# A change to a kernel

A Trainium2 kernel in Tile. Each change is traced through the code before it is run; then its result is given, and at the end why.

## The inputs

From the reference program:

~~~python
kernel_name = 'mk_decoder_postln_d2_seqx_r4_3867a3'
~~~

The reference program's inputs, by name, type and shape:

~~~text
x: float32 [4, 512, 512]
ctx_512: float32 [4, 512, 128]
L0_attn_Wq: float32 [512, 512]
L0_attn_bq: float32 [512]
L0_attn_Wk: float32 [512, 512]
L0_attn_bk: float32 [512]
L0_attn_Wv: float32 [512, 512]
L0_attn_bv: float32 [512]
L0_attn_Wo: float32 [512, 512]
L0_attn_bo: float32 [512]
L0_ffn_w_gate: float32 [2048, 512]
L0_ffn_w_up: float32 [2048, 512]
L0_ffn_w_down: float32 [512, 2048]
L1_attn_Wq: float32 [512, 512]
L1_attn_bq: float32 [512]
L1_attn_Wk: float32 [512, 512]
L1_attn_bk: float32 [512]
L1_attn_Wv: float32 [512, 512]
L1_attn_bv: float32 [512]
L1_attn_Wo: float32 [512, 512]
L1_attn_bo: float32 [512]
L1_xattn_Wq: float32 [128, 128]
L1_xattn_Wk: float32 [128, 128]
L1_xattn_gamma_raw: float32 []
L1_ffn_router_w: float32 [16, 512]
L1_ffn_router_bias: float32 [16]
L1_ffn_Wu: float32 [16, 512, 256]
L1_ffn_Wg: float32 [16, 512, 256]
L1_ffn_Wd: float32 [16, 256, 512]
L1_ffn_Su: float32 [1, 512, 512]
L1_ffn_Sg: float32 [1, 512, 512]
L1_ffn_Sd: float32 [1, 512, 512]
~~~

## The kernel

This version passes the check below. Parts that the changes do not touch are left out, as marked.

~~~python
import math
from contextlib import ExitStack, contextmanager, nullcontext
from itertools import chain, count
import numpy as np
import concourse.bass as bass
import concourse.tile as tile
from concourse import mybir
from concourse.bass import ts
from concourse.masks import make_causal_mask, make_identity
from concourse._compat import with_exitstack
F32 = mybir.dt.float32
BF16 = mybir.dt.bfloat16
# ... lines 13 to 15 left out
AX = mybir.AxisListType
PSUM = bass.MemoryType.PSUM
P = 128
B, S, D = 4, 512, 512
NT = S // P
NK = D // P
NE = 16
# ... lines 23 to 30 left out
SYNC = mybir.DependencyInfo(mybir.DependencyClass.Sync, mybir.DependencyReason.DATA)
@with_exitstack
def decoder_kernel(ctx: ExitStack, tc: tile.TileContext, a: dict, out: bass.AP):
    nc = tc.nc
    V, A, G, T = nc.vector, nc.scalar, nc.gpsimd, nc.tensor
    const = ctx.enter_context(tc.tile_pool(name="const", bufs=1))
    small = ctx.enter_context(tc.tile_pool(name="small", bufs=4))
    ps = {}
    @contextmanager
    def psum(pairs, tps, mms):
        with tc.tile_pool(name="ps_sc", bufs=pairs, space=PSUM) as sc, tc.tile_pool(
            name="ps_tp", bufs=tps, space=PSUM
        ) as tp, tc.tile_pool(name="ps_mm", bufs=mms, space=PSUM) as mm:
            ps.update(sc=sc, tp=tp, mm=mm)
            yield
    def psum_pair():
        return ps["sc"].tile([P, 2, 512], F32, tag="sc", name="sc")
    def psum_tp(dt=F32, n=4):
        return ps["tp"].tile([P, n, P], dt, tag="tp", name="tp")
    def psum_mm():
        return ps["mm"].tile([P, 512], F32, tag="mm", name="mm")
    ident = const.tile([P, P], F32, tag="ident", name="ident")
    make_identity(nc, ident)
    ident16 = const.tile([P, P], BF16, tag="ident16", name="ident16")
    make_identity(nc, ident16)
    mask16 = const.tile([P, P], BF16, tag="mask16", name="mask16")
    make_causal_mask(nc, mask16, NEG)
    eps_t = const.tile([P, 1], F32, tag="eps", name="eps_t")
    G.memset(eps_t, LN_EPS)
    ones = const.tile([P, P], F32, tag="ones", name="ones")
    G.memset(ones, 1.0)
    had = const.tile([P, P], F32, tag="had", name="had")
    nc.sync.dma_start(had, a["hadamard"])
    iota_i = const.tile([P, NE], mybir.dt.int32, tag="iotai", name="iota_i")
    G.iota(iota_i, pattern=[[1, NE]], base=0, channel_multiplier=0)
    iota = const.tile([P, NE], F32, tag="iota", name="iota")
    V.tensor_copy(iota, iota_i)
    thr = const.tile([P, B * NT], F32, tag="thr", name="thr")
    ctx_parts = [tc.dram_tile([P, B * S], BF16, name=f"ctx_part{k}") for k in range(3)]
    keys = [tc.dram_tile([P, 8, B * S], BF16, name=f"keys{k}") for k in range(2)]
    X = []
    for b in range(B):
        xb = const.tile([P, NT, D], F32, tag=f"x{b}", name=f"x{b}")
        X.append(xb)
    def load_x(b):
        nc.sync.dma_start(
            X[b], a["x"][ts(b, S), :].rearrange("(t p) d -> p t d", p=P)
        )
    def layernorm(b, x=None):
        x = X[b] if x is None else x
        st = small.tile([P, NT, 6], F32, tag="bst", name="bst")
        mv = small.tile([P, NT, 2], F32, tag="bmv", name="bmv")
        for i in range(NT):
            V.bn_stats(st[:, i, :], x[:, i, :])
            V.bn_aggr(mv[:, i, :], st[:, i, :])
        sd = small.tile([P, NT], F32, tag="bsd", name="bsd")
        A.activation(sd, mv[:, :, 1], AF.Sqrt, bias=eps_t)
        rs = small.tile([P, NT], F32, tag="brs", name="brs")
        V.reciprocal(rs, sd)
        for i in range(NT):
            V.tensor_scalar(
                x[:, i, :], x[:, i, :], mv[:, i, 0:1], rs[:, i : i + 1],
                ALU.subtract, ALU.mult,
            )
    def transposed(b, dst, scale=None):
        for i in range(NT):
            tp = psum_tp()
            for c in range(NK):
                T.transpose(tp[:, c, :], X[b][:, i, ts(c, P)], ident)
            if i % 2:
                A.activation(dst[:, :, ts(i, P)], tp, AF.Copy, scale=scale or 1.0)
            elif scale is None:
                V.tensor_copy(dst[:, :, ts(i, P)], tp)
            else:
                V.tensor_scalar(dst[:, :, ts(i, P)], tp, scale, None, ALU.mult)
# ... lines 106 to 111 stand in the diff
            w = {}
            bias = {}
            for k in "qkvo":
                if k in "qk":
                    bias[k] = wp.tile([P, NK], F32, tag="b" + k, name=pre + "b" + k)
                    nc.scalar.dma_start(bias[k], a[f"{pre}_attn_b{k}"])
                else:
                    bias[k] = wp.tile([P, D], F32, tag="b" + k, name=pre + "b" + k)
                    nc.scalar.dma_start(
                        bias[k], a[f"{pre}_attn_b{k}"].partition_broadcast(P)
                    )
                w[k] = wp.tile([P, NK, D], F32, tag="w" + k, name=pre + "w" + k)
                nc.scalar.dma_start(
                    w[k], a[f"{pre}_attn_W{k}"].rearrange("(c p) o -> p c o", p=P)
# ... lines 126 to 310 stand in the diff
            def call(*args, **kw):
                ins = op(*args, **kw)
                if last:
                    tc.add_manual_dep(ins.ins, last[0].name, ORDER, reason="in_order")
                last[:] = [ins.ins]
            return call
        return pinned(T.matmul), pinned(T.transpose)
    XD, XG, XP = 16, 8, 8
    KPART = (0, 1, 2, 0, 1, 2, 0, 1)
    def split_context(pool):
        for b in range(B):
            ct = pool.tile([P, S], F32, tag="ct", name="ct")
            nc.sync.dma_start(ct, a["ctxT"][:, ts(b, S)])
            G.tensor_scalar(ct, ct, 0.25, None, ALU.mult)
            for k in range(3):
                c = pool.tile([P, S], BF16, tag=f"ct{k}", name=f"ct{k}")
                G.tensor_copy(c, ct)
                nc.sync.dma_start(ctx_parts[k][:, ts(b, S)], c)
                if k < 2:
                    G.tensor_tensor(ct, ct, c, ALU.subtract)
            yield
        for p, k in enumerate(KPART):
            nc.sync.dma_start(
                keys[0][ts(p, XD)], ctx_parts[k].rearrange("(g d) t -> d g t", d=XD)
            )
        one = pool.tile([P, S], BF16, tag="ct0", name="ct0")
        G.memset(one, 1.0)
        for r in range(P // 32):
            nc.sync.dma_start(
                keys[1][32 * r : 32 * r + XD], ctx_parts[2].rearrange("(g d) t -> d g t", d=XD)
            )
            for b in range(B):
                nc.sync.dma_start(
                    keys[1][32 * r + XD : 32 * (r + 1), :, ts(b, S)],
                    one[:XD].unsqueeze(1).to_broadcast([XD, XG, S]),
                )
        yield
    def cross_attention(background):
        HD, NG, NJ, NP = XD, XG, 4, XP
        multiply, transpose = in_order()
        with tc.tile_pool(name="ck", bufs=1) as kp, tc.tile_pool(
            name="cx", bufs=2
        ) as xp, tc.tile_pool(name="cpt", bufs=3) as pt, tc.tile_pool(
            name="co", bufs=2
        ) as po:
            zero = kp.tile([P, D], F32, tag="zero", name="zero")
            G.memset(zero, 0.0)
            KS, KL, VA, XL = [], [], [], []
            for k in range(2):
                KS.append(kp.tile([P, NG, S], BF16, tag=f"ks{k}", name=f"ks{k}"))
                KL.append(kp.tile([P, NG, S], BF16, tag=f"kl{k}", name=f"kl{k}"))
                t = kp.tile([P, NT, NG, 32], F32, tag=f"va{k}", name=f"va{k}")
                V.memset(t, 1.0)
                VA.append(t)
            for k in range(3):
                t = kp.tile([P, NT, NJ, 32], BF16, tag=f"xl{k}", name=f"xl{k}")
                V.memset(t, 0.0)
                XL.append(t)
            def load(b):
                nc.sync.dma_start(KS[b % 2], keys[0][:, :, ts(b, S)])
                nc.sync.dma_start(KL[b % 2], keys[1][:, :, ts(b, S)])
                cv = xp.tile([P, NT, P], F32, tag="cv", name="cv")
                nc.sync.dma_start(
                    cv, a["ctx"][ts(b, S), :].rearrange("(t p) d -> p t d", p=P)
                )
                G.tensor_copy(
                    VA[b % 2][:, :, :, :HD], cv.rearrange("p t (g e) -> p t g e", e=HD)
                )
            def mine(n):
                b, g = divmod(n, NG)
                return X[b][:, :, g * NJ * HD : (g + 1) * NJ * HD].rearrange(
                    "p i (j e) -> p i j e", e=HD
                )
            XS, QS, QL, NM = {}, {}, {}, {}
            def split(n):
                b, g = divmod(n, NG)
                if g == 0:
                    load(b)
                xs = XS[n] = xp.tile([P, NT, NJ, NP, HD], BF16, tag="xs", name="xs")
                QS[n] = xp.tile([P, NJ, NT, P], BF16, tag="qs", name="qs", bufs=4)
                rest = xp.tile([P, NT, NJ, HD], F32, tag="rest", name="rest")
                src = mine(n)
                for k, (lo, hi) in enumerate(((0, 3), (3, 6), (6, 8))):
                    for p in range(lo, hi):
                        G.tensor_copy(xs[:, :, :, p, :], src if p == lo else xs[:, :, :, lo, :])
                    if k < 2:
                        G.tensor_tensor(rest, src, xs[:, :, :, lo, :], ALU.subtract)
                        src = rest
                G.tensor_copy(XL[n % 3][:, :, :, :HD], xs[:, :, :, NP - 1, :])
            def turn(n, h):
                tp = psum_tp(BF16, 8)
                for k in range(8):
                    j, i = divmod(k, NT)
                    transpose(
                        tp[:, k, :], XS[n][:, i, 2 * h + j].rearrange("p k e -> p (k e)"), ident16
                    )
                A.copy(QS[n][:, 2 * h : 2 * h + 2], tp.rearrange("p (j i) t -> p j i t", i=NT))
            def maxima(n, i, h):
                b, g = divmod(n, NG)
                if i == h == 0:
                    NM[n] = po.tile([P, NT, NJ], F32, tag="nm", name="nm")
                sc = psum_pair()
                for j in range(2):
                    multiply(
                        sc[:, j, :], QS[n][:, 2 * h + j, i, :], KS[b % 2][:, g, :],
                        start=True, stop=True,
                    )
                V.tensor_reduce(
                    NM[n][:, i, 2 * h : 2 * h + 2], sc, AX.X, ALU.max, negate=True
                )
                if i == NT - 1 and h:
                    nm, xl = NM[n], XL[n % 3]
                    V.tensor_copy(xl[:, :, :, HD], nm)
                    V.tensor_tensor(nm, nm, xl[:, :, :, HD], ALU.subtract)
                    V.tensor_copy(xl[:, :, :, HD + 1], nm)
                    V.tensor_tensor(xl[:, :, :, HD + 2], nm, xl[:, :, :, HD + 1], ALU.subtract)
            def least(n):
                tp = psum_tp(BF16)
                for i in range(NT):
                    transpose(
                        tp[:, i, :], XL[n % 3][:, i].rearrange("p j e -> p (j e)"), ident16
                    )
                ql = QL[n] = xp.tile([P, NT * P], BF16, tag="ql", name="ql")
                A.copy(ql, tp.rearrange("p i t -> p (i t)"))
            def softmax(n, kb):
                b, g = divmod(n, NG)
                p = pt.tile([P, NJ, S], F32, tag="p", name="p")
                sc = [psum_pair() for _ in range(NJ // 2)]
                for j in range(NJ):
                    multiply(
                        sc[j // 2][:, j % 2, :], KS[b % 2][:, g, ts(kb, P)],
                        QS[n][:, j].rearrange("p i t -> p (i t)"), start=True, stop=False,
                    )
                for j in range(NJ):
                    rows = slice(32 * j, 32 * (j + 1))
                    multiply(
                        sc[j // 2][:, j % 2, :], KL[b % 2][rows, g, ts(kb, P)], QL[n][rows],
                        start=False, stop=True,
                    )
                for h in range(NJ // 2):
                    A.activation(p[:, 2 * h : 2 * h + 2, :], sc[h], AF.Exp)
                return p
            def values(n, kb, o, p):
                b, g = divmod(n, NG)
                for j in range(NJ):
                    multiply(
                        o[32 * j : 32 * (j + 1), :], VA[b % 2][:, kb, g, :], p[:, j, :],
                        start=(kb == 0), stop=(kb == NT - 1),
                    )
            def finish(n, o):
                b, g = divmod(n, NG)
                oT = po.tile([P, S], F32, tag="oT", name="oT")
                A.copy(oT, o)
                yield
                tp = psum_tp()
                for i in range(NT):
                    transpose(tp[:, i, :], oT[:, ts(i, P)], ident)
                tv = tp.rearrange("p i (j e) -> p i j e", e=32)
                ri = small.tile([P, NT, NJ], F32, tag="ri", name="ri")
                V.reciprocal(ri, tv[:, :, :, HD])
                oc = po.tile([P, NT, NJ, HD], F32, tag="oc", name="oc")
                V.tensor_tensor(
                    oc, tv[:, :, :, :HD],
                    ri.unsqueeze(3).to_broadcast([P, NT, NJ, HD]), ALU.mult,
                )
                G.tensor_tensor(mine(n), oc, mine(n), ALU.add)
                if g == NG - 1:
                    layernorm(b)
            total = B * NG
# ... lines 480 to 484 left out
            for t in range(NT * total + 7):
                (n, i), k, v = divmod(t, NT), t - 5, t - 6
                if n < total:
                    maxima(n, i, 0)
                late, p = p, softmax(*divmod(k, NT)) if 0 <= k < NT * total else None
                if late:
                    if v % NT == 0:
                        o = psum_mm()
                    values(*divmod(v, NT), o, late)
                    if v % NT == NT - 1:
                        end = finish(v // NT, o)
                        next(end)
                if n < total:
                    maxima(n, i, 1)
                if i == 0 and 0 < n <= total:
                    least(n - 1)
                elif i in (1, 2) and n + 1 < total:
                    turn(n + 1, i - 1)
                elif i == 3:
                    next(end, None) if end else None
                    if n + 2 < total:
                        split(n + 2)
                if t > 2 * NT:
                    background()
                if i == 0 and 0 < n <= NS:
                    nc.sync.dma_start(
                        xs[ts(n - 1, LS * P), :].rearrange("(j p) d -> p j d", p=P),
                        zero.unsqueeze(1).to_broadcast([P, LS, D]),
                    )
            next(end, None)
    def ternary(pool, stage, name, rows, cols):
        src = a[name].rearrange("(c p) o -> p c o", p=P)
        nc_, step = rows // P, 1024
        q = pool.tile([P, nc_, cols], BF16, tag=name, name=name + "_q")
        if cols >= step:
            pieces = [(slice(c, c + 1), ts(h, step)) for c in range(nc_) for h in range(cols // step)]
        else:
            k = step // cols
            pieces = [(slice(c, c + k), slice(0, cols)) for c in range(0, nc_, k)]
        def load(p):
            shape = src[:, p[0], p[1]].shape
            w = stage.tile(list(shape), F32, tag="w", name="w")
            nc.sync.dma_start(w, src[:, p[0], p[1]])
            return w
        def steps():
            part = small.tile([P, len(pieces)], F32, tag="wpart", name="wpart")
            for n, p in enumerate(pieces):
                V.tensor_reduce(
                    part[:, n : n + 1], load(p), AX.XY, ALU.add, apply_absolute_value=True
                )
                yield
            tot = small.tile([P, 1], F32, tag="wtot", name="wtot")
            V.tensor_reduce(tot, part, AX.X, ALU.add)
            yield
            ps = psum_tp().rearrange("p n t -> p (n t)")
            T.matmul(ps[:, :1], ones, tot, start=True, stop=True)
            V.tensor_scalar(mean, ps[:, :1], 1.0 / (rows * cols), Q_EPS, ALU.mult, ALU.max)
            inv = small.tile([P, 1], F32, tag="winv", name="winv")
            V.reciprocal(inv, mean)
            for p in pieces:
                w = load(p)
                V.tensor_scalar(w, w, inv, MAGIC, ALU.mult, ALU.add)
                V.tensor_scalar(w, w, MAGIC - 1.0, MAGIC + 1.0, ALU.max, ALU.min)
                A.activation(q[:, p[0], p[1]], w, AF.Copy, bias=-MAGIC)
                yield
        mean = pool.tile([P, 1], F32, tag=name + "m", name=name + "_m")
        return q, mean, steps()
    def ffn0(gate, up, down):
        NC, H = NF // P, NF // 2
        c2 = float(np.float32(1.0 / np.sqrt(NF)))
        with tc.tile_pool(name="fx", bufs=2) as xp, tc.tile_pool(
            name="fh", bufs=3
        ) as hp, tc.tile_pool(name="fy", bufs=3) as yp:
            (wg, mg, _), (wu, mu, _), (wd, md, _) = gate, up, down
            pe, dve, act, pool = ({} for _ in range(4))
# ... lines 560 to 565 left out
            def multiply(*args, **kw):
                then(pe, T.matmul(*args, **kw))
            def transpose(*args):
                then(pe, T.transpose(*args))
            def act_copy(*args):
                then(act, A.copy(*args))
            def act_fn(*args, **kw):
                then(act, A.activation(*args, **kw))
            def g(op, *args):
                then(pool, getattr(G, op)(*args))
            def part(t):
                return X[t // NT][:, t % NT, :]
            state = [{} for _ in range(B * NT)]
            def scales(m, r, c):
                v("tensor_scalar", m, m, c, Q_EPS, ALU.mult, ALU.max)
                v("reciprocal", r, m)
                v("tensor_scalar", r, r, 128.0, c, ALU.mult, ALU.mult)
            def largest(t):
                d = state[t]
                m = small.tile([P, 1], F32, tag="qm", name="qm")
                v("tensor_reduce", m, part(t), AX.X, ALU.max, True)
                d["r"] = small.tile([P, 1], F32, tag="qr", name="qr")
                scales(m, d["r"], 1.0)
                for k, w in (("sg", mg), ("su", mu)):
                    d[k] = small.tile([P, 1], F32, tag=k, name=k)
                    g("tensor_scalar", d[k], m, w, 1.0 / 128.0, ALU.mult, ALU.mult)
            def integers(t):
                d = state[t]
                tq = xp.tile([P, D], F32, tag="t", name="t")
                d["xq"] = xp.tile([P, D], BF16, tag="xq", name="xq")
                v("tensor_scalar", tq, part(t), d["r"], MAGIC, ALU.mult, ALU.add)
                v("tensor_scalar", d["xq"], tq, MAGIC, 127.0, ALU.subtract, ALU.min)
            def turned(t):
                d = state[t]
                tp = psum_tp(BF16)
                for c in range(NK):
                    transpose(tp[:, c, :], d["xq"][:, ts(c, P)], ident16)
                d["xqT"] = xp.tile([P, NK, P], BF16, tag="xqT", name="xqT")
                act_copy(d["xqT"], tp)
            def first(t, f):
# ... lines 606 to 638 left out
            def level(t, n, half, on):
                d = state[t]
                src, dst = (d["y"], d["z"]) if n % 2 == 0 else (d["z"], d["y"])
                src, dst = (
# ... lines 643 to 651 left out
            def largest2(t):
# ... lines 653 to 657 left out
                d["sd"] = small.tile([P, 1], F32, tag="sd", name="sd")
# ... lines 659 to 679 left out
            def residual(t):
                d, x, (b, i) = state[t], part(t), divmod(t, NT)
                v("scalar_tensor_tensor", x, d["pd"], d["sd"], x, ALU.mult, ALU.add)
                if i == 0:
                    d["mv"] = small.tile([P, NT, 2], F32, tag="bmv", name="bmv")
                else:
                    d["mv"] = state[t - 1]["mv"]
                st = small.tile([P, 6], F32, tag="bst1", name="bst1")
                v("bn_stats", st, x)
                v("bn_aggr", d["mv"][:, i, :], st)
                if i == NT - 1:
                    sd = small.tile([P, NT], F32, tag="bsd", name="bsd")
                    act_fn(sd, d["mv"][:, :, 1], AF.Sqrt, bias=eps_t)
                    d["rs"] = sd
            def normalized(t):
                d = state[t]
                rs = small.tile([P, NT], F32, tag="brs", name="brs")
# ... lines 697 to 703 left out
            total = B * NT
            def at(q, behind, work, *args):
# ... lines 706 to 745 left out
        def tile(self, b, i):
            if self.b != b:
                self.b = b
                cT = self.pool.tile([P, S], F32, tag="scT", name="scT")
                nc.sync.dma_start(cT, a["ctxT"][:, ts(b, S)])
                self.qk = []
                for k in range(2):
                    ps = psum_tp().rearrange("p n t -> p (n t)")
                    T.matmul(ps, self.w[k], cT, start=True, stop=True)
                    t = self.pool.tile([P, S], F32, tag=f"sqk{k}", name=f"sqk{k}")
                    V.tensor_copy(t, ps)
                    self.qk.append(t)
            ps = psum_tp().rearrange("p n t -> p (n t)")
            T.matmul(ps, self.qk[0][:, ts(i, P)], self.qk[1], start=True, stop=True)
            s = self.pool.tile([P, S], F32, tag="sim", name="sim")
            A.activation(s, ps, AF.Copy, scale=float(np.float32(1.0 / (math.sqrt(32.0) * 4))))
            return s
# ... lines 763 to 797 left out
    NBP = NS * LS
    def experts(xs, ys):
        with tc.tile_pool(name="mx", bufs=1) as xp:
# ... lines 801 to 816 left out
            G.affine_select(
                lower, ones16, pattern=[[1, P]], compare_op=ALU.is_gt, fill=0.0,
                base=0, channel_multiplier=-1,
# ... lines 820 to 827 left out
            xT = []
            def route(b):
                pr = psum_mm()
# ... lines 831 to 841 left out
                nm = small.tile([P, NT], F32, tag="rm", name="rm")
# ... lines 843 to 874 left out
            def shared(b, acc):
                for half in range(2):
                    h = xp.tile([P, F // P, S], F32, tag="sh", name="sh", bufs=2)
                    for f in range(F // P):
                        col = ts(half * (F // P) + f, P)
                        pp = psum_pair()
# ... lines 881 to 889 left out
                    for k in range(NT // 2):
                        po = psum_pair()
# ... lines 892 to 902 left out
            with tc.tile_pool(name="sims3", bufs=1) as sp, tc.tile_pool(name="adj", bufs=2) as ap:
# ... lines 904 to 909 left out
                rest = sp.tile([P, 1], F32, tag="rest", name="rest")
# ... lines 911 to 941 left out
            first = xp.tile([P, NE], F32, tag="first", name="first")
            V.tensor_tensor(first, end, nb, ALU.subtract)
            V.tensor_scalar(first, first, float(P), None, ALU.mult)
            row = xp.tile([P, TT, NE], F32, tag="row", name="row")
# ... lines 946 to 968 left out
            new = xp.tile([1, NBP], F32, tag="new", name="new")
# ... lines 970 to 985 left out
            with tc.tile_pool(name="mw", bufs=1) as wp, tc.tile_pool(name="mh", bufs=3) as hp:
# ... lines 987 to 989 left out
                for k in range(LS):
                    for s in range(NS):
# ... lines 992 to 1010 left out
                        for e in sent:
                            tc.add_manual_dep(d.ins, e.ins.name, SYNC, reason="all rows are there")
# ... lines 1013 to 1017 left out
                        pp = psum_pair()
# ... lines 1019 to 1058 left out
    def selecting(batches, pool, before=()):
# ... lines 1060 to 1064 left out
    with tc.tile_pool(name="sims", bufs=1) as mp:
        selection, background = selecting((0, 1), mp, split_context(mp))
# ... lines 1067 to 1070 left out
    with tc.tile_pool(name="tern", bufs=1) as qp:
        with tc.tile_pool(name="tst", bufs=2) as sp, psum(3, 1, 1):
# ... lines 1073 to 1084 left out
    with tc.tile_pool(name="sims2", bufs=1) as mp:
        selection, background = selecting((2, 3), mp)
# ... lines 1087 to 1092 left out
def _laid_out(i):
# ... lines 1094 to 1097 left out
    for n in ("L0_attn", "L1_attn"):
        for k in "qkvo":
            m[f"{n}_W{k}"] = c(i[f"{n}_W{k}"].T)
            bias = i[f"{n}_b{k}"]
# ... lines 1102 to 1132 left out
~~~

## The check

Each version is built for the chip and then run in the instruction-level simulator with its race detector on. The run must end, and the outputs must be finite and agree with the reference within bounds. A version can fail by a data race, a semaphore race, a deadlock, NaN or inf, wrong values, a read of memory that it has not written, or a refusal by the build. The simulator fills memory that was never written with NaN and refuses most reads of bytes that still belong to an earlier tile. Tile gives a tile its slot at its first write; tiles of one tag take their slots in the order in which the code first writes them, while other ready work may be reordered; a deadlock over slots is found when the kernel is built.

## Change 1, to the kernel above

~~~diff
--- before.py
+++ after.py
@@ -106,6 +106,7 @@
     def self_attention(pre, first, background=lambda: None):
         HD, NG, NJ = 32, 4, 4
         scale = 1.0 / math.sqrt(HD)
+        multiply, transpose = T.matmul, T.transpose
         with tc.tile_pool(name=pre + "w", bufs=1) as wp, tc.tile_pool(
             name=pre + "qkv", bufs=2
         ) as qp, tc.tile_pool(name=pre + "o", bufs=2) as po:
@@ -126,185 +127,255 @@
                 )
             pick = wp.tile([P, NJ, P], BF16, tag="pick", name="pick")
             G.memset(pick, 0.0)
+            spread = wp.tile([P, P], BF16, tag="spread", name="spread")
+            G.memset(spread, 0.0)
             for r in range(NJ):
                 G.memset(pick[32 * r : 32 * r + 3, r, :], 1.0)
+                G.memset(spread[32 * r : 32 * r + 6, 32 * r : 32 * (r + 1)], 1.0)
+                G.memset(spread[32 * r : 32 * r + 3, 32 * r : 32 * (r + 1)], 0.0)
+            mask2 = wp.tile([P, 4 * P], BF16, tag="mask2", name="mask2")
+            G.memset(mask2, 0.0)
+            for k in (2, 3):
+                G.tensor_copy(mask2[:, ts(k, P)], mask16)
             PM = []
             VA = []
             for k in range(2):
                 t = wp.tile([P, NT, NJ, 32], BF16, tag=f"pm{k}", name=f"pm{k}")
                 G.memset(t, 0.0)
                 PM.append(t)
-                t = wp.tile([P, NT, 4 * NG, 2 * HD], F32, tag=f"va{k}", name=f"va{k}")
-                G.memset(t, 1.0)
+                t = wp.tile([P, NT, 4 * NG, HD], F32, tag=f"va{k}", name=f"va{k}")
                 VA.append(t)
-            def project(b):
-                xt = wp.tile([P, NK, S], F32, tag="xt", name="xt")
+            XT, Q, K, ST, SUM, NM, O = {}, {}, {}, {}, {}, {}, {}
+            def load(b):
+                XT[b] = qp.tile([P, NK, S], F32, tag="xt", name="xt")
                 if first:
                     nc.sync.dma_start(
-                        xt, a["xT"][:, ts(b, S)].rearrange("(c p) t -> p c t", p=P)
+                        XT[b], a["xT"][:, ts(b, S)].rearrange("(c p) t -> p c t", p=P)
                     )
                     load_x(b)
-                else:
-                    transposed(b, xt)
-                G.tensor_tensor(
-                    X[b], X[b], bias["o"].unsqueeze(1).to_broadcast([P, NT, D]), ALU.add
-                )
-                qT = qp.tile([P, NK, S], F32, tag="qT", name="qT")
-                kT = qp.tile([P, NK, S], F32, tag="kT", name="kT")
-                va = VA[b % 2]
-                for f in range(NK):
-                    pp = psum_pair()
-                    for j, k in enumerate("qk"):
-                        for c in range(NK):
-                            T.matmul(
-                                pp[:, j, :], w[k][:, c, ts(f, P)], xt[:, c, :],
-                                start=(c == 0), stop=(c == NK - 1),
-                            )
-                    V.tensor_scalar(
-                        qT[:, f, :], pp[:, 0, :], bias["q"][:, f : f + 1], scale,
-                        ALU.add, ALU.mult,
-                    )
-                    A.activation(
-                        kT[:, f, :], pp[:, 1, :], AF.Identity, bias=bias["k"][:, f : f + 1]
-                    )
-                    pv = psum_mm()
+            def turned(b, i):
+                if not first:
+                    tp = psum_tp()
                     for c in range(NK):
-                        T.matmul(
-                            pv, xt[:, c, ts(f, P)], w["v"][:, c, :],
+                        transpose(tp[:, c, :], X[b][:, i, ts(c, P)], ident)
+                    A.copy(XT[b][:, :, ts(i, P)], tp)
+                G.tensor_tensor(X[b][:, i, :], X[b][:, i, :], bias["o"], ALU.add)
+            def project(b, f, k):
+                xt = XT[b]
+                if k == "q" and f == 0:
+                    Q[b] = qp.tile([P, NK, S], F32, tag="qT", name="qT")
+                    K[b] = qp.tile([P, NK, S], F32, tag="kT", name="kT")
+                pp = psum_mm()
+                for c in range(NK):
+                    if k == "v":
+                        multiply(
+                            pp, xt[:, c, ts(f, P)], w[k][:, c, :],
                             start=(c == 0), stop=(c == NK - 1),
                         )
+                    else:
+                        multiply(
+                            pp, w[k][:, c, ts(f, P)], xt[:, c, :],
+                            start=(c == 0), stop=(c == NK - 1),
+                        )
+                if k == "q":
+                    V.tensor_scalar(
+                        Q[b][:, f, :], pp, bias["q"][:, f : f + 1], scale, ALU.add, ALU.mult
+                    )
+                elif k == "k":
+                    A.activation(K[b][:, f, :], pp, AF.Identity, bias=bias["k"][:, f : f + 1])
+                else:
                     V.tensor_tensor(
-                        va[:, f, :, :HD], pv.rearrange("p (h e) -> p h e", e=HD),
+                        VA[b % 2][:, f], pp.rearrange("p (h e) -> p h e", e=HD),
                         bias["v"].rearrange("p (h e) -> p h e", e=HD), ALU.add,
                     )
-                    yield qT, kT, va
-            def maxima(g, i, qkv, nm):
-                qT, kT, _ = qkv
-                n = (i + 1) * P
-                sc = [psum_pair() for _ in range(NJ // 2)]
+            def maxima(n, i):
+                b, g = divmod(n, NG)
+                if n not in ST:
+                    ST[n] = po.tile([P, NT, 2, NJ], F32, tag="st", name="st")
+                    SUM[n] = po.tile([P, NT, NJ], F32, tag="sum", name="sum")
+                st = ST[n]
+                m = i + 1
+                if i > 1:
+                    sc = [psum_pair() for _ in range(NJ // 2)]
+                    at = [sc[r // 2][:, r % 2, : m * P] for r in range(NJ)]
+                elif i == 1:
+                    sc = psum_pair().rearrange("p b (s j e) -> p b s j e", s=2, e=P)
+                    at = [sc[:, r // 2, :, r % 2, :] for r in range(NJ)]
+                    for h in range(2):
+                        multiply(
+                            sc[:, h].rearrange("p s j e -> p (s j e)"), ident16, mask2,
+                            start=True, stop=False,
+                        )
+                else:
+                    sc = psum_pair()[:, 0, :].rearrange("p (j e) -> p j e", e=P)
+                    at = [sc[:, r, :] for r in range(NJ)]
+                    multiply(
+                        sc, ident16, mask16.unsqueeze(1).to_broadcast([P, NJ, P]),
+                        start=True, stop=False,
+                    )
                 for r in range(NJ):
                     rows = slice(HD * r, HD * (r + 1))
-                    T.matmul(
-                        sc[r // 2][:, r % 2, :n], qT[rows, g, ts(i, P)], kT[rows, g, :n],
-                        start=True, stop=False,
-                    )
+                    keys_ = K[b][rows, g, : m * P]
+                    if i == 1:
+                        keys_ = keys_.rearrange("d (s e) -> d s e", e=P)
+                    multiply(
+                        at[r], Q[b][rows, g, ts(i, P)], keys_, start=(i > 1), stop=(i < 2)
+                    )
+                if i > 1:
+                    for r in range(NJ):
+                        multiply(at[r][:, i * P :], ident16, mask16, start=False, stop=True)
+                    for h in range(NJ // 2):
+                        V.tensor_reduce(
+                            st[:, i, 0, 2 * h : 2 * h + 2], sc[h][:, :, : m * P], AX.X, ALU.max,
+                            negate=True,
+                        )
+                elif i == 1:
+                    V.tensor_reduce(
+                        st[:, i, 0, :].rearrange("p (b j) -> p b j", j=2),
+                        sc.rearrange("p b s j e -> p b j s e"), AX.XY, ALU.max, negate=True,
+                    )
+                else:
+                    V.tensor_reduce(st[:, i, 0, :], sc, AX.X, ALU.max, negate=True)
                 for r in range(NJ):
-                    T.matmul(
-                        sc[r // 2][:, r % 2, n - P : n], ident16, mask16,
-                        start=False, stop=True,
-                    )
-                for h in range(NJ // 2):
-                    V.tensor_reduce(
-                        nm[:, i, 2 * h : 2 * h + 2], sc[h][:, :, :n], AX.X, ALU.max, negate=True
-                    )
-            def parts(g, nm):
-                pm = PM[g % 2]
-                rest = po.tile([P, NT, NJ], F32, tag="rest", name="rest")
-                V.tensor_copy(pm[:, :, :, 0], nm)
-                V.tensor_tensor(rest, nm, pm[:, :, :, 0], ALU.subtract)
-                V.tensor_copy(pm[:, :, :, 1], rest)
-                V.tensor_tensor(pm[:, :, :, 2], rest, pm[:, :, :, 1], ALU.subtract)
+                    e = po.tile([P, m * P], BF16, tag="e", name="e")
+                    A.activation(
+                        e if i != 1 else e.rearrange("p (s e) -> p s e", e=P), at[r], AF.Exp,
+                        bias=st[:, i, 0, r : r + 1], accum_out=SUM[n][:, i, r : r + 1],
+                    )
+            def parts(n):
+                st, pm = ST[n], PM[n % 2]
+                V.reciprocal(st[:, :, 1, :], SUM[n])
+                to = [
+                    pm[:, :, :, k : k + 6].rearrange("p i j (k c) -> p i k j c", c=3)[..., 0]
+                    for k in range(3)
+                ]
+                rest = po.tile([P, NT, 2, NJ], F32, tag="rest", name="rest")
+                V.tensor_copy(to[0], st)
+                V.tensor_tensor(rest, st, to[0], ALU.subtract)
+                V.tensor_copy(to[1], rest)
+                V.tensor_tensor(to[2], rest, to[1], ALU.subtract)
+            def least(n):
                 tp = psum_tp(BF16)
                 for i in range(NT):
-                    T.transpose(tp[:, i, :], pm[:, i].rearrange("p j e -> p (j e)"), ident16)
-                nmT = po.tile([P, S], BF16, tag="nmT", name="nmT")
-                A.copy(nmT, tp.rearrange("p i t -> p (i t)"))
-                return nmT
-            def softmax(g, kb, qkv, nmT):
-                qT, kT, _ = qkv
+                    transpose(
+                        tp[:, i, :], PM[n % 2][:, i].rearrange("p j e -> p (j e)"), ident16
+                    )
+                NM[n] = po.tile([P, S], BF16, tag="nmT", name="nmT")
+                A.copy(NM[n], tp.rearrange("p i t -> p (i t)"))
+            PR = {}
+            def softmax(n, kb):
+                b, g = divmod(n, NG)
                 q = slice(kb * P, S)
-                n = S - kb * P
-                p = po.tile([P, NJ, n], F32, tag=f"p{kb}", name=f"p{kb}", bufs=1)
-                sc = [psum_pair() for _ in range(NJ // 2)]
+                m = S - kb * P
+                p = PR[kb] = po.tile([P, NJ, m], F32, tag=f"p{kb}", name=f"p{kb}", bufs=1)
+                per = 512 // m if m < 384 else 1
+                banks = NJ // per
+                sc = [psum_pair() for _ in range(-(-banks // 2))]
+                at = [
+                    sc[(r // per) // 2][:, (r // per) % 2, (r % per) * m : (r % per + 1) * m]
+                    for r in range(NJ)
+                ]
+                for r in range(NJ):
+                    multiply(
+                        at[r], pick[:, r, :], NM[n][:, q], start=(r % per == 0), stop=False
+                    )
                 for r in range(NJ):
                     rows = slice(HD * r, HD * (r + 1))
-                    T.matmul(
-                        sc[r // 2][:, r % 2, :n], kT[rows, g, ts(kb, P)], qT[rows, g, q],
-                        start=True, stop=False,
-                    )
-                for r in range(NJ):
-                    T.matmul(
-                        sc[r // 2][:, r % 2, :n], pick[:, r, :], nmT[:, q],
-                        start=False, stop=False,
-                    )
-                for r in range(NJ):
-                    T.matmul(sc[r // 2][:, r % 2, :P], mask16, ident16, start=False, stop=True)
-                for h in range(NJ // 2):
-                    A.activation(p[:, 2 * h : 2 * h + 2, :], sc[h][:, :, :n], AF.Exp)
-                return p
-            def values(g, o, pr, va, kbs):
-                for kb in kbs:
+                    multiply(
+                        at[r], K[b][rows, g, ts(kb, P)], Q[b][rows, g, q], start=False, stop=True
+                    )
+                for h, pair in enumerate(sc):
+                    each = NJ // len(sc)
+                    heads = p[:, each * h : each * (h + 1), :]
+                    if per == 1:
+                        A.activation(heads, pair[:, :, :m], AF.Exp)
+                    else:
+                        src = pair[:, : banks, :]
+                        A.activation(
+                            heads.rearrange("p (b j) e -> p b (j e)", j=per), src, AF.Exp
+                        )
+                    G.affine_select(
+                        heads[:, :, :P], heads[:, :, :P], pattern=[[0, each], [1, P]],
+                        compare_op=ALU.is_ge, fill=0.0, base=0, channel_multiplier=-1,
+                    )
+            def values(n):
+                b, g = divmod(n, NG)
+                o = psum_pair()
+                for kb in range(NT):
                     for j in range(NJ):
-                        cols = slice(64 * (j % 2), 64 * (j % 2 + 1))
-                        T.matmul(
-                            o[cols, j // 2, kb * P :], va[:, kb, NJ * g + j, :], pr[kb][:, j, :],
-                            start=(kb == 0), stop=(kb == NT - 1),
+                        multiply(
+                            o[HD * j : HD * (j + 1), 0, kb * P :], VA[b % 2][:, kb, NJ * g + j, :],
+                            PR[kb][:, j, :], start=(kb == 0), stop=(kb == NT - 1),
                         )
-                    background()
-            def finish(g, oT, oc):
-                for h in range(2):
-                    tp = psum_tp()
-                    for i in range(NT):
-                        T.transpose(tp[:, i, :], oT[:, h, ts(i, P)], ident)
-                    tv = tp.rearrange("p i (j e) -> p i j e", e=2 * HD)
-                    ri = small.tile([P, NT, 2], F32, tag="ri", name="ri")
-                    V.reciprocal(ri, tv[:, :, :, HD])
-                    f = (NJ * g + 2 * h) * HD
-                    V.tensor_tensor(
-                        oc[:, :, f : f + 2 * HD].rearrange("p i (j e) -> p i j e", e=HD),
-                        tv[:, :, :, :HD], ri.unsqueeze(3).to_broadcast([P, NT, 2, HD]), ALU.mult,
-                    )
-            def output(b, oc):
+                multiply(o[:, 1, :], spread, NM[n], start=True, stop=True)
+                if g == 0:
+                    O[b] = po.tile([P, NG, S], F32, tag="oT", name="oT")
+                u = po.tile([P, S], F32, tag="u", name="u")
+                A.copy(u, o[:, 0, :])
+                V.tensor_tensor(O[b][:, g, :], u, o[:, 1, :], ALU.mult)
+            def output(b):
+                x = X[b]
+                st = small.tile([P, NT, 6], F32, tag="bst", name="bst")
+                mv = small.tile([P, NT, 2], F32, tag="bmv", name="bmv")
                 for i in range(NT):
-                    tp = psum_tp()
-                    for c in range(NK):
-                        T.transpose(tp[:, c, :], oc[:, i, ts(c, P)], ident)
-                    ocT = po.tile([P, NK, P], F32, tag="ocT", name="ocT")
-                    A.copy(ocT, tp)
                     pw = psum_mm()
                     for c in range(NK):
-                        T.matmul(
-                            pw, ocT[:, c, :], w["o"][:, c, :],
+                        multiply(
+                            pw, O[b][:, c, ts(i, P)], w["o"][:, c, :],
                             start=(c == 0), stop=(c == NK - 1),
                         )
-                    V.tensor_tensor(X[b][:, i, :], pw, X[b][:, i, :], ALU.add)
-                layernorm(b)
+                    V.tensor_tensor(x[:, i, :], pw, x[:, i, :], ALU.add)
+                    V.bn_stats(st[:, i, :], x[:, i, :])
+                    V.bn_aggr(mv[:, i, :], st[:, i, :])
+                    if i < NT - 1:
+                        yield
+                sd = small.tile([P, NT], F32, tag="bsd", name="bsd")
+                A.activation(sd, mv[:, :, 1], AF.Sqrt, bias=eps_t)
+                rs = small.tile([P, NT], F32, tag="brs", name="brs")
+                V.reciprocal(rs, sd)
+                for i in range(NT):
+                    V.tensor_scalar(
+                        x[:, i, :], x[:, i, :], mv[:, i, 0:1], rs[:, i : i + 1],
+                        ALU.subtract, ALU.mult,
+                    )
+                    yield
             total = B * NG
-            for qkv in project(0):
+            load(0)
+            for i in range(NT):
+                turned(0, i)
+            for f in range(NK):
+                for k in "qkv":
+                    project(0, f, k)
+            late = iter(())
+            for t in range(NT * total + 6):
+                n, m = divmod(t, NT)
+                k = t - 5
+                if n < total:
+                    maxima(n, NT - 1 - m)
+                if m == 0 and 0 < n <= total:
+                    least(n - 1)
+                if 0 <= k < NT * total:
+                    softmax(k // NT, (2, 1, 0, 3)[k % NT])
+                if m == 1 and n > 1:
+                    values(n - 2)
+                if m == NT - 1 and n < total:
+                    parts(n)
+                b = (t - 2) // (NT * NG) + 1
+                if b < B and t >= 2:
+                    u = (t - 2) % (NT * NG)
+                    if u == 0:
+                        load(b)
+                    if u < NT:
+                        turned(b, u)
+                b, u = (t - 6) // (NT * NG) + 1, (t - 6) % (NT * NG)
+                if b < B and t >= 6 and u % NT < 3:
+                    project(b, u // NT, "qkv"[u % NT])
+                next(late, None)
+                if m == 1 and n > 1 and (n - 2) % NG == NG - 1:
+                    late = output((n - 2) // NG)
+                background()
+            for _ in late:
                 pass
-            new, old, nmT, oT, oc = qkv, None, None, None, None
-            for n in range(total + 1):
-                b, g = divmod(n, NG)
-                if g == 0 and n < total:
-                    new = qkv
-                    coming = project(b + 1) if b + 1 < B else iter(())
-                pr = []
-                nm = po.tile([P, NT, NJ], F32, tag="nm", name="nm")
-                for i in range(NT):
-                    if n < total:
-                        maxima(g, i, new, nm)
-                    if n:
-                        pr.append(softmax((n - 1) % NG, i, old, nmT))
-                    if i == 1 and oT is not None:
-                        if n % NG == 2:
-                            oc = po.tile([P, NT, D], F32, tag="oc", name="oc", bufs=1)
-                        finish((n - 2) % NG, oT, oc)
-                        if n % NG == 1:
-                            output(n // NG - 1, oc)
-                if n:
-                    o = psum_pair()
-                    values((n - 1) % NG, o, pr, old[2], range(NT // 2))
-                if n < total:
-                    nmT = parts(g, nm)
-                if n:
-                    values((n - 1) % NG, o, pr, old[2], range(NT // 2, NT))
-                    oT = po.tile([P, 2, S], F32, tag="oT", name="oT")
-                    V.tensor_copy(oT[:, 0, :], o[:, 0, :])
-                    A.copy(oT[:, 1, :], o[:, 1, :])
-                old = new
-                qkv = next(coming, qkv)
-            finish(NG - 1, oT, oc)
-            output(B - 1, oc)
     def in_order():
         last = []
         def pinned(op):
~~~

### Trace

1. Hunk by hunk.
- Head of `self_attention`: `multiply, transpose` become plain `T.matmul, T.transpose`.
- Constants: new `spread` [128,128] and `mask2` [128,512], both bf16. `VA[k]` shrinks from 64 to 32 columns per head, and its memset to 1.0 goes.
- `load`, `turned` and `project` replace the old generator. `xt` moves to `qp` (two slots), and each projection uses one `mm` bank.
- `maxima` packs heads into fewer banks for i=0 and i=1, and adds `e` and `SUM[n]`.
- `parts` writes six columns of `PM`, and `least` transposes them to `NM[n]`.
- `softmax` packs heads for kb=2,3, stores its tile in `PR[kb]`, and masks with `affine_select`.
- `values` reads `PR[kb]`, adds a `spread` matmul and writes `O[b]`. `output` becomes a generator.
- The driver becomes one loop over t in 0..69.

2. `spread`. The block at rows 32r..32r+5 is set to 1.0, then rows 32r..32r+2 back to 0.0, so rows 32r+3..32r+5 hold ones over columns 32r..32r+31. Each memset starts at a multiple of 32. As lhsT it sums three rows of `NM` per head into that head's 32 partitions.

3. Do those rows hold the reciprocal? `pm[:, :, :, k : k + 6]` split with c=3 and `[..., 0]` addresses columns k and k+3, in shape [P, NT, 2, NJ], the shape of `st`. So columns 0..2 hold the parts of -max and 3..5 those of 1/sum. Columns 6..31 stay at the memset zero. `pick` reads only rows 32r..32r+2. The layout agrees.

4. `maxima`, i=3: n=512, four heads in four banks, as before. i=1: `sc` is [P, b, s, j, e]. Bank b holds heads 2b and 2b+1, and s=1 is columns 256..511, exactly blocks 2 and 3 of `mask2`. The mask matmul has start=True over the whole bank, so by the written bits the head matmuls with start=False accumulate. i=0: one bank, four heads of 128 columns, seeded by the broadcast `mask16`. Values are right. The reduce over XY of "p b j s e" has four free dims and output [P,2,2].

5. Row tiles. For i=0 the four head matmuls contract over partitions 32r..32r+31 and all write one bank; for i=1 two do, and `softmax` with kb=3 puts four in one bank. The Trainium skill's PSUM page says different row tiles must not access one bank at the same time and that such writes raise a collision on hardware. The old code gave each row tile its own bank. Queue order alone does not separate these. Whether the race detector models overlap between two matmuls of one engine is not shown, so this stays an open hazard.

6. Sums. `A.activation(..., bias=st[:, i, 0, r : r + 1], accum_out=SUM[n][:, i, r : r + 1])` writes all four i before `parts(n)` at m=3, since i = 3-m. `e` is a bf16 scratch but the accumulator output is fp32. Every byte of `SUM[n]` and of `st[:, :, 0, :]` is written before it is read.

7. `softmax` flags. kb=2: m=256, per=2, banks=2, one pair. r=0 starts bank 0, and r=1 has start=False over cleared bits and overwrites its own columns. kb=3: m=128, per=4, one bank, only r=0 starts. By the bits, the second loop adds. All starts precede all adds, so no group loses its bits. The Exp view `p b (j e)` matches the tile's order. `affine_select` keeps e - p >= 0, which is query >= key on the diagonal block.

8. `values` itself. Column tiles at partitions 32j, kb=0 starts all 512 columns in each quadrant, and later kb cover suffixes. `O[b][:, g, :]` has row 32j+e of chunk g, which is feature 128g+32j+e, matching `w["o"]`. The product has one PSUM input. The memset of `VA` is not missed: `project(b, f, "v")` writes all of `VA[b % 2][:, f]`.

9. Buffer lifetimes. `K[2]` is first written around t=23; the last `softmax` of batch 0 is at t=20. `VA[0]` is rewritten from t=24 on; `values(3)` is at t=21. `NM[n]` is made at t=4n+4, used by `values(n)` at 4n+9, and `NM[n+2]` comes at 4n+12. Two slots suffice.

10. Now `PR`, keyed by kb only. Are all four entries still of group n when `values(n)` is traced? Trips: t=5, k=0: `softmax(0, 2)`. t=6: `softmax(0, 1)`. t=7: `softmax(0, 0)`. t=8, k=3: `softmax(0, 3)`. t=9: divmod gives n=2, m=1, and k=4, so `softmax(k // NT, (2, 1, 0, 3)[k % NT])` is `softmax(1, 2)`. It stands above `if m == 1 and n > 1: values(n - 2)` in the body.

11. In that call, `p = PR[kb] = po.tile(...)` rebinds `PR[2]` to group 1's tile before `values(0)` runs. `values(0)` then reads `PR[kb][:, j, :]` with kb=2 from group 1, and kb=0,1,3 from group 0. The shapes agree at [P,4,256], so nothing refuses it. Group 0's kb=2 tile is never read by a matmul.

12. A middle trip: t=25, n=6, m=1, k=20: `softmax(5, 2)` precedes `values(4)`. The same slip occurs, and at a batch edge (t=21: `softmax(4, 2)` before `values(3)`) the weights even belong to the next batch. Last trips: t=65, k=60: `softmax(15, 2)` before `values(14)`. t=69, k=64 is out of range, so only `values(15)` is correct.

13. Does Tile's tracking rescue it? Dependencies follow the tile object accessed. The new tile is written before it is read, and the old one is released after its own writers and the select. With bufs=1 there is no cycle, no stale read and no unwritten byte. The data is finite and simply belongs to another head group.

14. Size of the error. For queries 256..511, keys 256..383 get another group's exponentials, normalised by this group's sum. That is an error of the order of the attention output itself, in 15 of 16 groups, feeding later layers and the expert routing.

15. Space and the tail. `VA` gives back 16 KiB and `oc` 8 KiB, against about 8 KiB each for `xt` and `oT` plus small tiles, so growth is not a concern. `output` has seven or so steps between t=21 and the next assignment at t=37, and the last is drained by `for _ in late`.

16. Ranking. The `PR[2]` overwrite is certain on every schedule, because it is fixed by trace order. The row-tile bank sharing is a possible collision whose detection is not shown. The forecast is finite but wrong values.

Verdict before the run: it gives wrong values (chance of passing: 4 in 100).

### Result

The version failed with a data race.

~~~text
PsumBankConflict: PSUM bank conflict (core 0): PE WRITE(sc_393) and the earlier PE WRITE(sc_393) both use PSUM bank 4, partitions 0-31, and nothing orders them: the earlier instruction is PE instruction #64 and engine PE is only synchronized with PE instructions through #46. PSUM collision: two Tensor Engine matmuls from different row tiles (stationary operands at SBUF partitions 0 and 32, tiling mode 32x128) write the same PSUM bank quadrant (partitions 0-127 and 0-127) without ordering. The PE array runs different row tiles of one tiling mode concurrently; on trn2 this is NRT error 1004 (PSUM_COLLISION) at 4 or more fp32 columns per matmul and silently wrong sums at 1-2 columns.
Prior Instruction I-396 :  PE Matmult out=[dt.float32@sc_393_set:[[1024, 128], [256, 2], [1, 128]]] in=[dt.float32@kT_175_set:[[2048, 32], [1, 256]], dt.float32@qT_174_set+128:[[2048, 32], [1, 128]]] start_tensor_calc=False stop_tensor_calc=True tile_size=(32, 128) tile_position=(0, 0) 
Current Instruction I-397 :  PE Matmult out=[dt.float32@sc_393_set+128:[[1024, 128], [256, 2], [1, 128]]] in=[dt.float32@kT_175_set+65536:[[2048, 32], [1, 256]], dt.float32@qT_174_set+65664:[[2048, 32], [1, 128]]] start_tensor_calc=False stop_tensor_calc=True tile_size=(32, 128) tile_position=(32, 0) 
~~~

## Trying a fix

Step 5 found it: I-396 and I-397 are `maxima` heads 0 and 1 at i=1, row positions 0 and 32, both in `sc_393`, bank 4. Each head needs its own bank, also at i=0 and in `softmax`, kb=2 and 3. Steps 10 to 12's `PR[2]` fault needs `values` first.

~~~diff
--- before.py
+++ after.py
@@ -134,8 +134,4 @@
                 G.memset(spread[32 * r : 32 * r + 6, 32 * r : 32 * (r + 1)], 1.0)
                 G.memset(spread[32 * r : 32 * r + 3, 32 * r : 32 * (r + 1)], 0.0)
-            mask2 = wp.tile([P, 4 * P], BF16, tag="mask2", name="mask2")
-            G.memset(mask2, 0.0)
-            for k in (2, 3):
-                G.tensor_copy(mask2[:, ts(k, P)], mask16)
             PM = []
             VA = []
@@ -196,49 +192,23 @@
                 st = ST[n]
                 m = i + 1
-                if i > 1:
-                    sc = [psum_pair() for _ in range(NJ // 2)]
-                    at = [sc[r // 2][:, r % 2, : m * P] for r in range(NJ)]
-                elif i == 1:
-                    sc = psum_pair().rearrange("p b (s j e) -> p b s j e", s=2, e=P)
-                    at = [sc[:, r // 2, :, r % 2, :] for r in range(NJ)]
-                    for h in range(2):
-                        multiply(
-                            sc[:, h].rearrange("p s j e -> p (s j e)"), ident16, mask2,
-                            start=True, stop=False,
-                        )
-                else:
-                    sc = psum_pair()[:, 0, :].rearrange("p (j e) -> p j e", e=P)
-                    at = [sc[:, r, :] for r in range(NJ)]
-                    multiply(
-                        sc, ident16, mask16.unsqueeze(1).to_broadcast([P, NJ, P]),
-                        start=True, stop=False,
-                    )
+                sc = [psum_pair() for _ in range(NJ // 2)]
+                at = [sc[r // 2][:, r % 2, : m * P] for r in range(NJ)]
                 for r in range(NJ):
                     rows = slice(HD * r, HD * (r + 1))
-                    keys_ = K[b][rows, g, : m * P]
-                    if i == 1:
-                        keys_ = keys_.rearrange("d (s e) -> d s e", e=P)
                     multiply(
-                        at[r], Q[b][rows, g, ts(i, P)], keys_, start=(i > 1), stop=(i < 2)
-                    )
-                if i > 1:
-                    for r in range(NJ):
-                        multiply(at[r][:, i * P :], ident16, mask16, start=False, stop=True)
-                    for h in range(NJ // 2):
-                        V.tensor_reduce(
-                            st[:, i, 0, 2 * h : 2 * h + 2], sc[h][:, :, : m * P], AX.X, ALU.max,
-                            negate=True,
-                        )
-                elif i == 1:
+                        at[r], Q[b][rows, g, ts(i, P)], K[b][rows, g, : m * P],
+                        start=True, stop=False,
+                    )
+                for r in range(NJ):
+                    multiply(at[r][:, i * P :], ident16, mask16, start=False, stop=True)
+                for h in range(NJ // 2):
                     V.tensor_reduce(
-                        st[:, i, 0, :].rearrange("p (b j) -> p b j", j=2),
-                        sc.rearrange("p b s j e -> p b j s e"), AX.XY, ALU.max, negate=True,
-                    )
-                else:
-                    V.tensor_reduce(st[:, i, 0, :], sc, AX.X, ALU.max, negate=True)
+                        st[:, i, 0, 2 * h : 2 * h + 2], sc[h][:, :, : m * P], AX.X, ALU.max,
+                        negate=True,
+                    )
                 for r in range(NJ):
                     e = po.tile([P, m * P], BF16, tag="e", name="e")
                     A.activation(
-                        e if i != 1 else e.rearrange("p (s e) -> p s e", e=P), at[r], AF.Exp,
+                        e, at[r], AF.Exp,
                         bias=st[:, i, 0, r : r + 1], accum_out=SUM[n][:, i, r : r + 1],
                     )
@@ -269,15 +239,8 @@
                 m = S - kb * P
                 p = PR[kb] = po.tile([P, NJ, m], F32, tag=f"p{kb}", name=f"p{kb}", bufs=1)
-                per = 512 // m if m < 384 else 1
-                banks = NJ // per
-                sc = [psum_pair() for _ in range(-(-banks // 2))]
-                at = [
-                    sc[(r // per) // 2][:, (r // per) % 2, (r % per) * m : (r % per + 1) * m]
-                    for r in range(NJ)
-                ]
+                sc = [psum_pair() for _ in range(NJ // 2)]
+                at = [sc[r // 2][:, r % 2, :m] for r in range(NJ)]
                 for r in range(NJ):
-                    multiply(
-                        at[r], pick[:, r, :], NM[n][:, q], start=(r % per == 0), stop=False
-                    )
+                    multiply(at[r], pick[:, r, :], NM[n][:, q], start=True, stop=False)
                 for r in range(NJ):
                     rows = slice(HD * r, HD * (r + 1))
@@ -288,11 +251,5 @@
                     each = NJ // len(sc)
                     heads = p[:, each * h : each * (h + 1), :]
-                    if per == 1:
-                        A.activation(heads, pair[:, :, :m], AF.Exp)
-                    else:
-                        src = pair[:, : banks, :]
-                        A.activation(
-                            heads.rearrange("p (b j) e -> p b (j e)", j=per), src, AF.Exp
-                        )
+                    A.activation(heads, pair[:, :, :m], AF.Exp)
                     G.affine_select(
                         heads[:, :, :P], heads[:, :, :P], pattern=[[0, each], [1, P]],
@@ -355,8 +312,8 @@
                 if m == 0 and 0 < n <= total:
                     least(n - 1)
+                if m == 1 and n > 1:
+                    values(n - 2)
                 if 0 <= k < NT * total:
                     softmax(k // NT, (2, 1, 0, 3)[k % NT])
-                if m == 1 and n > 1:
-                    values(n - 2)
                 if m == NT - 1 and n < total:
                     parts(n)
~~~

Every score bank now receives matmuls of one row tile only, beside full-array mask or `pick` matmuls, as in the passing kernel. At t=9 `values(0)` reads all four tiles of group 0 before `softmax(1, 2)` rebinds `PR[2]`. Two pairs per call were already used for the wide blocks, so slots should suffice. The remaining risk is hidden: the accumulated sums, the selection after Exp, or routing sensitive to small differences. Chance of passing: 77 in 100.

The patched version produced NaN or inf.

~~~text
NonfiniteError: dt.float32@sc_13216_set:[[1024, 128], [1, 1024]]_acted has 7 nonfinite elements, 0.005340576171875%
~~~

### A second try, on top of the first

The bank conflict is gone and the run reaches values, so the first cause held; it hid another fault. The message names an Exp over a whole pair of 1024 columns, with 7 nonfinite elements. In `self_attention` that is likely `softmax` at kb=0, where m=512. Row maxima in `NM[n]` cover permitted keys only, because `maxima` adds `mask16` before reducing. `softmax` now evaluates Exp on raw future keys too, and `affine_select` zeroes them afterwards. For query 0 the maximum is key 0's score alone, so a later key's score may exceed it by more than about 88, where fp32 Exp overflows. Change 1 set this off by dropping the `mask16`, `ident16` matmul. A repair can mask before Exp at every kb; restoring that matmul makes the select redundant.

~~~diff
--- before.py
+++ after.py
@@ -246,14 +246,12 @@
                     rows = slice(HD * r, HD * (r + 1))
                     multiply(
-                        at[r], K[b][rows, g, ts(kb, P)], Q[b][rows, g, q], start=False, stop=True
-                    )
+                        at[r], K[b][rows, g, ts(kb, P)], Q[b][rows, g, q], start=False, stop=False
+                    )
+                for r in range(NJ):
+                    multiply(at[r][:, :P], mask16, ident16, start=False, stop=True)
                 for h, pair in enumerate(sc):
                     each = NJ // len(sc)
                     heads = p[:, each * h : each * (h + 1), :]
                     A.activation(heads, pair[:, :, :m], AF.Exp)
-                    G.affine_select(
-                        heads[:, :, :P], heads[:, :, :P], pattern=[[0, each], [1, P]],
-                        compare_op=ALU.is_ge, fill=0.0, base=0, channel_multiplier=-1,
-                    )
             def values(n):
                 b, g = divmod(n, NG)
~~~

With `mask16` added in PSUM, future keys reach Exp far below the row maximum and give zero, while permitted scores stay at or near zero and below. The mask matmul uses the full array and each bank still holds one head, so no row tiles meet again. No buffer is added. What remains is whether the accumulated sums and split reciprocals are close enough for the expert routing. Chance of passing: 83 in 100.

The patched version passed the check.

The runs confirm that one row tile per bank clears the conflict and that masking before Exp clears the nonfinite values; the patched version was not run on a chip. The nonfinite message alone does not name the line, since the Exp in `cross_attention` also covers a whole pair; that the last patch changes only the masking in `softmax` and then passes points to that Exp. It cures both. It gives up the packed banks at i=0, i=1, kb=2 and kb=3, `affine_select`, and issuing `softmax` ahead of `values` at m=1. That reordering answers the `PR[2]` fault, but no run tested it alone.

## Why change 1 failed

Bank sharing: different row tiles may not write one bank quadrant at the same time, even in disjoint columns. The rule stands in the message and in the Trainium skill's PSUM page. Before the change `sc[r // 2][:, r % 2, :n]` gave each head its own bank, in `maxima` and in `softmax`. A chip would be harmed: the reported matmuls write 256 columns each, above the four at which error 1004 is measured.

Overflow: a mask applied after Exp cannot keep Exp itself in range. The maximum bounds only the keys it was taken over, and `maxima` takes it after adding `mask16`. Before the change `T.matmul(sc[r // 2][:, r % 2, :P], mask16, ident16, start=False, stop=True)` lowered the future keys in PSUM first. The select put the zeros in the right places, but too late for the intermediate value.

`PR[2]`: a tile looked up by `kb` alone must be read before the next group rebinds the entry. The old kernel passed its own list `pr` to `values`.

The trace in hindsight. Step 5 had the cause of the first failure and left it open: "Whether the race detector models overlap between two matmuls of one engine is not shown". The page's rule, and the fact that no line stands between the r=0 and r=1 matmuls in the loop, settle before any run that the code is unsafe on a chip; the result shows that the check counts such a collision as a race. Step 5 also omitted kb=2, where `per` is 2 and two row tiles share a bank.

Step 7 tested only which elements `affine_select` keeps, and not what Exp is given. Steps 13 and 16 then called the data finite without looking at the value between Exp and the select, and the first try's run stopped at such a value. The question to ask was over which keys the maximum had been taken.

Step 16 ranked the `PR[2]` overwrite first. That fault is real by trace order, though no run showed its values, but it harms results only from `values(0)` at t=9, while the bank conflict comes at t=2. The patched version calls `values(n - 2)` before `softmax`.

Step 4's "Values are right" holds only for sums done one after another.

To carry over. When a change packs several heads' scores into one PSUM bank, check the start partition of each matmul's SBUF operands: if they are different row tiles of one tiling mode and their outputs share a quadrant of the bank, disjoint columns and queue order do not make the shared bank safe. When it moves a causal mask behind Exp, check that the subtracted maximum also covers the keys not yet masked, or that their scores cannot exceed it far enough to overflow.
